# A change to a kernel

A Trainium2 kernel in Tile for eight cores. Each change is traced through the code before it is run; then its result is given, and at the end why.

## The inputs

From the reference program:

~~~python
kernel_name = 'mk_decoder_preln_d1_seqx_r4_25435a'
~~~

The reference program's inputs, by name, type and shape, before any split over the cores:

~~~text
x: bfloat16 [8, 512, 256]
ctx_1024: bfloat16 [8, 64, 256]
L0_attn_Wq: bfloat16 [256, 256]
L0_attn_bq: bfloat16 [256]
L0_attn_Wk: bfloat16 [256, 256]
L0_attn_bk: bfloat16 [256]
L0_attn_Wv: bfloat16 [256, 256]
L0_attn_bv: bfloat16 [256]
L0_attn_Wo: bfloat16 [256, 256]
L0_xattn_ln_gamma: bfloat16 [256]
L0_xattn_ln_beta: bfloat16 [256]
L0_xattn_w_q: bfloat16 [256, 1024]
L0_xattn_w_kv: bfloat16 [256, 2048]
L0_xattn_w_out: bfloat16 [1024, 256]
L0_xattn_b_out: bfloat16 [256]
L0_xattn_gate: bfloat16 [1]
L0_ffn_proj: bfloat16 [256, 16]
L0_ffn_C1: bfloat16 [16, 128]
L0_ffn_Win1: bfloat16 [257, 128]
L0_ffn_Wout1: bfloat16 [1024, 128]
L0_ffn_C2: bfloat16 [16, 128]
L0_ffn_Win2: bfloat16 [1025, 128]
L0_ffn_Wout2: bfloat16 [256, 128]
~~~

## The kernel

This version passes the check below. Lines that stand in the diff are not repeated here, as marked.

~~~python
import numpy as np
import ml_dtypes
import concourse.bass as bass
import concourse.tile as tile
from concourse import mybir
from concourse.kernels.custom_comms.mesh import tile_mesh_allgather_device
BF = mybir.dt.bfloat16
F32 = mybir.dt.float32
AF = mybir.ActivationFunctionType
OP = mybir.AluOpType
AX = mybir.AxisListType
def input_shard_spec():
    b = ("core_a", "core_b", "hbm")
    return {"x": (b, None, None), "ctx_1024": (b, None, None)}
# ... lines 15 to 39 stand in the diff
    V, S, G, T, SP = nc.vector, nc.scalar, nc.gpsimd, nc.tensor, nc.sync
    x_in = ins["x"]
    out = outs[0]
    cb_np, cf_np = _consts()
    cb_d = nc.inline_tensor(cb_np, name="cb_c")
    cf_d = nc.inline_tensor(cf_np, name="cf_c")
    from contextlib import ExitStack
# ... lines 47 to 140 stand in the diff
            for i, s in enumerate(src):
                V.bn_stats(st[:, i, :], s)
                V.bn_aggr(mv[:, i, :], st[:, i, :])
            lr = wp.tile([128, n], F32, name=name + "lr")
            r = wp.tile([128, n], F32, name=name + "r")
# ... lines 146 to 342 stand in the diff
            mv = wp.tile([128, 2], F32, name="gmv")
            V.bn_stats(st[:], lg[:])
            V.bn_aggr(mv[:], st[:])
            lr = wp.tile([128, 1], F32, name="glr")
            rh = wp.tile([128, 1], F32, name="grh")
            S.activation(lr[:], mv[:, 1:2], AF.Ln, bias=epsc(1e-5))
            S.activation(rh[:], lr[:], AF.Exp, scale=-0.5, bias=epsc(float(-np.log(2.0))))
            so = wp.tile([128, 16], F32, name="so")
            tmp = wp.tile([128, 16], F32, name="gtmp")
            V.max(so[:, 0:8], lg[:])
            V.match_replace(tmp[:], so[:, 0:8], lg[:], -3.0e38)
            V.max(so[:, 8:16], tmp[:])
            zz = wp.tile([128, 32], F32, name="zz")
            zu = wp.tile([128, 16], F32, name="zu")
            V.tensor_scalar(zz[:, 0:16], so[:], so[:, 0:1], rh[:], op0=OP.subtract, op1=OP.mult)
            V.tensor_scalar(zu[:], lg[:], so[:, 0:1], rh[:], op0=OP.subtract, op1=OP.mult)
            V.tensor_tensor(zz[:, 16:32], zz[:, 0:16], zz[:, 0:16], op=OP.mult)
            cs = wp.tile([128, 32], F32, name="cs")
            V.tensor_tensor_scan(cs[:], m32, zz[:], 0.0, op0=OP.mult, op1=OP.add)
            mean = wp.tile([128, 16], F32, name="mean")
            V.tensor_tensor(mean[:], cs[:, 0:16], invk, op=OP.mult)
            t = wp.tile([128, 16], F32, name="gt")
            V.tensor_tensor(t[:], cs[:, 0:16], mean[:], op=OP.mult)
            V.scalar_tensor_tensor(t[:], t[:], 1.0, cs[:, 16:32], op0=OP.add, op1=OP.subtract)
            dl = wp.tile([128, 16], F32, name="dl")
            V.scalar_tensor_tensor(dl[:], t[:], 0.0, invk, op0=OP.max, op1=OP.mult)
            dc = wp.tile([128, 16], F32, name="dc")
# ... lines 370 to 376 stand in the diff
            cnt = wp.tile([128, 1], F32, name="cnt")
            V.scalar_tensor_tensor(t[:], w[:], 0.0, dl[:], op0=OP.add, op1=OP.is_le, accum_out=cnt[:])
            tau = wp.tile([128, 16], F32, name="tau")
            V.tensor_tensor(tau[:], mean[:], sq[:], op=OP.subtract)
# ... lines 381 to 428 stand in the diff
~~~

## The check

Each version is built for the chip and then run in the instruction-level simulator with its race detector on. The run must end, and the outputs must be finite and agree with the reference within bounds. A version can fail by a data race, a semaphore race, a deadlock, NaN or inf, wrong values, a read of memory that it has not written, or a refusal by the build. The simulator fills memory that was never written with NaN and refuses most reads of bytes that still belong to an earlier tile. Tile gives a tile its slot at its first write; tiles of one tag take their slots in the order in which the code first writes them, while other ready work may be reordered; a deadlock over slots is found when the kernel is built. The race detector takes semaphore waits and drains, with what follows from them, as order. Queue order serves between TensorE's matmuls and transposes, except in the row-tile case below; on another engine it does not order a compute instruction's write after an earlier compute instruction's read, whatever the distance. It also counts as data races, when nothing orders them, two engines on one PSUM bank and 32-partition quadrant, reads included; two matmuls from different row tiles of one tiling mode into one bank and quadrant; and two Pool instructions in which different Q7 cores both read or both write the same 16 partitions, the cores being counted from each operand's start partition. A wait on an engine's compute instruction covers its earlier compute instructions. Most reads of SBUF or PSUM bytes last written under another tensor's name are refused, padding included.

## Change 1, to the kernel above

~~~diff
--- before.py
+++ after.py
@@ -15,25 +15,23 @@
 def _consts():
     bf = ml_dtypes.bfloat16
     ident = np.eye(128, dtype=np.float32)
-    blk = np.zeros((128, 2), np.float32)
-    blk[:64, 0] = 1.0
-    blk[64:, 1] = 1.0
+    blk = np.zeros((128, 8, 16), np.float32)
+    for hp in range(8):
+        blk[:64, hp, 2 * hp] = 1.0
+        blk[64:, hp, 2 * hp + 1] = 1.0
     sel = np.zeros((128, 8, 128), np.float32)
     for h in range(16):
         sel[h, h // 2, (h % 2) * 64 : (h % 2) * 64 + 64] = 1.0
-    cb = np.concatenate([ident, blk, sel.reshape(128, 1024)], axis=1).astype(bf)
+    cb = np.concatenate([ident, blk.reshape(128, 128), sel.reshape(128, 1024)], axis=1).astype(bf)
     invk = np.tile(1.0 / np.arange(1, 17, dtype=np.float32), (128, 1))
     kv = np.tile(np.arange(1, 17, dtype=np.float32), (128, 1))
     m32 = np.ones((128, 32), np.float32)
     m32[:, 0] = 0.0
     m32[:, 16] = 0.0
-    aug = np.zeros((128, 4), np.float32)
-    for j in range(4):
-        aug[32 * j + 16, 0] = 1.0
-        aug[32 * j + 17, 1] = 1.0
-        aug[32 * j + 16, 2] = -4.0e9
-        aug[32 * j + 17, 3] = -4.0e9
-    cf = np.concatenate([invk, kv, m32, aug], axis=1).astype(np.float32)
+    msk = np.ones((128, 2), np.float32)
+    msk[127, 0] = 0.0
+    msk[0, 1] = 0.0
+    cf = np.concatenate([invk, kv, m32, msk], axis=1).astype(np.float32)
     return cb, cf
 def kernel(tc, ins, outs):
     nc = tc.nc
@@ -47,94 +45,107 @@
     with ExitStack() as es:
         cp = es.enter_context(tc.tile_pool(name="const", bufs=1))
         wp = es.enter_context(tc.tile_pool(name="work", bufs=2))
-        ps = es.enter_context(tc.tile_pool(name="ps", bufs=3, space=bass.MemoryType.PSUM))
-        pm = es.enter_context(tc.tile_pool(name="pm", bufs=2, space=bass.MemoryType.PSUM))
+        ps = es.enter_context(tc.tile_pool(name="ps", bufs=2, space=bass.MemoryType.PSUM))
+        px_ = es.enter_context(tc.tile_pool(name="px", bufs=1, space=bass.MemoryType.PSUM))
+        pm = es.enter_context(tc.tile_pool(name="pm", bufs=1, space=bass.MemoryType.PSUM))
+        mt = pm.tile([128, 2, 256], F32, name="mt")
+        pvt = pm.tile([128, 3, 8, 17], F32, name="pvt")
         def const(shape, dt, name):
             return cp.tile(shape, dt, name=name)
         def slot():
             return ps.tile([128, 1024], F32, name="slot")
-        def misc(shape, dt=F32):
-            return pm.tile(shape, dt, name="misc")
+        def xslot(shape=(128, 1024), dt=F32):
+            return px_.tile(list(shape), dt, name="xslot")
+        turn = [0]
+        def misc(shape, dt=F32, k=None):
+            if k is None:
+                k = turn[0] = 1 - turn[0]
+            v = mt[:, k, :]
+            if dt == BF:
+                v = v.bitcast(BF)
+            n = int(np.prod(shape[1:]))
+            v = v[0 : shape[0], 0:n]
+            if len(shape) == 3:
+                v = v.rearrange("p (a b) -> p a b", a=shape[1])
+            return v
+        S.preload_act_table_set("natural_log_exp_and_others")
         x_sb = const([128, 4, 256], BF, "x_sb")
         xv = x_in[0].rearrange("(i p) e -> p i e", p=128)
-        cb = const([128, 128 + 2 + 1024], BF, "cb")
-        cf = const([128, 68], F32, "cf")
+        cb = const([128, 128 + 128 + 1024], BF, "cb")
+        cf = const([128, 66], F32, "cf")
         wqk = const([128, 2, 2, 256], BF, "wqk")
         rows = const([128, 128], BF, "rows")
-        G.memset(rows[:], 0.0)
-        SP.dma_start(out=x_sb[:, 0:2, :], in_=xv[:, 0:2, :])
-        S.dma_start(out=wqk[:, 0], in_=ins["L0_attn_Wq"].rearrange("(a p) e -> p a e", p=128))
-        SP.dma_start(out=x_sb[:, 2:4, :], in_=xv[:, 2:4, :])
-        S.dma_start(out=wqk[:, 1], in_=ins["L0_attn_Wk"].rearrange("(a p) e -> p a e", p=128))
-        G.dma_start(out=cb[:, 0:130], in_=cb_d[:, 0:130])
-        G.dma_start(out=cf[:], in_=cf_d[:, :])
+        rows2 = const([128, 128], BF, "rows2")
         wv = const([128, 2, 256], BF, "wv")
         wo = const([128, 2, 256], BF, "wo")
         bvb = const([128, 256], BF, "bvb")
+        ctx = const([64, 256], BF, "ctx")
+        wkv = const([128, 2, 2048], BF, "wkv")
+        wxq = const([128, 2, 1024], BF, "wxq")
+        wxo = const([128, 8, 256], BF, "wxo")
+        gb = const([128, 257], BF, "gb")
+        proj = const([128, 2, 16], BF, "proj")
+        c12 = const([16, 2, 128], BF, "c12")
+        win1 = const([128, 2, 128], BF, "win1")
+        wout1 = const([128, 8, 128], BF, "wout1")
+        win2 = const([128, 8, 128], BF, "win2")
+        wout2 = const([128, 2, 128], BF, "wout2")
+        wqkT = const([128, 2, 2, 16, 32], BF, "wqkT")
+        Vs = const([128, 4, 16, 17], BF, "Vs")
+        kvbd = const([128, 2, 8, 128], BF, "kvbd")
+        def two(n):
+            return ins[n].rearrange("(a p) e -> p a e", p=128)
+        V.memset(rows[:], 0.0)
+        V.memset(wqkT[:], 0.0)
+        V.memset(rows2[:], 0.0)
+        V.memset(Vs[:, :, :, 16:17], 1.0)
         rv = rows.rearrange("p (j d) -> p j d", j=4)
-        SP.dma_start(out=rv[0:4, :, 0:16], in_=ins["L0_attn_bq"].rearrange("(g j d) -> g j d", g=4, j=4))
-        SP.dma_start(out=rv[4:8, :, 0:16], in_=ins["L0_attn_bk"].rearrange("(g j d) -> g j d", g=4, j=4))
-        SP.dma_start(out=rows[8:10, :], in_=ins["L0_xattn_ln_gamma"].rearrange("(a p) -> a p", a=2))
-        SP.dma_start(out=rows[10:12, :], in_=ins["L0_xattn_ln_beta"].rearrange("(a p) -> a p", a=2))
-        SP.dma_start(out=rows[12:13, :], in_=ins["L0_ffn_Win1"][256:257, :])
-        SP.dma_start(out=rows[13:14, :], in_=ins["L0_ffn_Win2"][1024:1025, :])
-        S.dma_start(out=wv[:], in_=ins["L0_attn_Wv"].rearrange("(a p) e -> p a e", p=128))
+        SP.dma_start(out=x_sb[:, 0:2, :], in_=xv[:, 0:2, :])
+        G.dma_start(out=cb[:, 0:128], in_=cb_d[:, 0:128])
+        SP.dma_start(out=x_sb[:, 2:4, :], in_=xv[:, 2:4, :])
+        SP.dma_start(out=wqk[:, 1], in_=two("L0_attn_Wk"))
+        SP.dma_start(out=wqk[:, 0], in_=two("L0_attn_Wq"))
+        G.dma_start(out=rv[0:4, :, 0:16], in_=ins["L0_attn_bq"].rearrange("(g j d) -> g j d", g=4, j=4))
+        G.dma_start(out=rv[4:8, :, 0:16], in_=ins["L0_attn_bk"].rearrange("(g j d) -> g j d", g=4, j=4))
+        SP.dma_start(out=wv[:], in_=two("L0_attn_Wv"))
         G.dma_start(out=bvb[:], in_=ins["L0_attn_bv"][:].unsqueeze(0).broadcast_to([128, 256]))
-        S.dma_start(out=wo[:], in_=ins["L0_attn_Wo"].rearrange("(a p) e -> p a e", p=128))
-        ctx = const([64, 256], BF, "ctx")
+        G.dma_start(out=cf[:], in_=cf_d[:, :])
+        SP.dma_start(out=wo[:], in_=two("L0_attn_Wo"))
         SP.dma_start(out=ctx[:], in_=ins["ctx_1024"][0])
-        wkv = const([128, 2, 2048], BF, "wkv")
-        SP.dma_start(out=wkv[:], in_=ins["L0_xattn_w_kv"].rearrange("(a p) e -> p a e", p=128))
-        wxq = const([128, 2, 1024], BF, "wxq")
-        SP.dma_start(out=wxq[:], in_=ins["L0_xattn_w_q"].rearrange("(a p) e -> p a e", p=128))
-        wxo = const([128, 8, 256], BF, "wxo")
-        SP.dma_start(out=wxo[:], in_=ins["L0_xattn_w_out"].rearrange("(a p) e -> p a e", p=128))
-        gb = const([128, 257], BF, "gb")
+        SP.dma_start(out=wkv[:], in_=two("L0_xattn_w_kv"))
+        SP.dma_start(out=wxq[:], in_=two("L0_xattn_w_q"))
+        SP.dma_start(out=wxo[:], in_=two("L0_xattn_w_out"))
+        G.memset(kvbd[:, 0], 0.0)
+        G.memset(kvbd[:, 1], 0.0)
+        G.dma_start(out=rows2[0:2, :], in_=ins["L0_xattn_ln_gamma"].rearrange("(a p) -> a p", a=2))
+        G.dma_start(out=rows2[2:4, :], in_=ins["L0_xattn_ln_beta"].rearrange("(a p) -> a p", a=2))
+        G.dma_start(out=rows2[4:5, :], in_=ins["L0_ffn_Win1"][256:257, :])
+        G.dma_start(out=rows2[5:6, :], in_=ins["L0_ffn_Win2"][1024:1025, :])
         G.dma_start(out=gb[:, 0:256], in_=ins["L0_xattn_b_out"][:].unsqueeze(0).broadcast_to([128, 256]))
         G.dma_start(out=gb[:, 256:257], in_=ins["L0_xattn_gate"][:].unsqueeze(0).broadcast_to([128, 1]))
-        G.dma_start(out=cb[:, 130:], in_=cb_d[:, 130:])
-        proj = const([128, 2, 16], BF, "proj")
-        G.dma_start(out=proj[:], in_=ins["L0_ffn_proj"].rearrange("(a p) e -> p a e", p=128))
-        c12 = const([128, 2, 128], BF, "c12")
-        G.memset(c12[:], 0.0)
-        G.dma_start(out=c12[0:16, 0, :], in_=ins["L0_ffn_C1"][:, :])
-        G.dma_start(out=c12[0:16, 1, :], in_=ins["L0_ffn_C2"][:, :])
-        win1 = const([128, 2, 128], BF, "win1")
+        G.dma_start(out=cb[:, 128:], in_=cb_d[:, 128:])
+        SP.dma_start(out=proj[:], in_=two("L0_ffn_proj"))
+        SP.dma_start(out=c12[:, 0, :], in_=ins["L0_ffn_C1"][:, :])
+        SP.dma_start(out=c12[:, 1, :], in_=ins["L0_ffn_C2"][:, :])
         SP.dma_start(out=win1[:], in_=ins["L0_ffn_Win1"][0:256, :].rearrange("(a p) r -> p a r", p=128))
-        wout1 = const([128, 8, 128], BF, "wout1")
-        SP.dma_start(out=wout1[:], in_=ins["L0_ffn_Wout1"].rearrange("(a p) r -> p a r", p=128))
-        win2 = const([128, 8, 128], BF, "win2")
+        SP.dma_start(out=wout1[:], in_=two("L0_ffn_Wout1"))
         SP.dma_start(out=win2[:], in_=ins["L0_ffn_Win2"][0:1024, :].rearrange("(a p) r -> p a r", p=128))
-        wout2 = const([128, 2, 128], BF, "wout2")
-        SP.dma_start(out=wout2[:], in_=ins["L0_ffn_Wout2"].rearrange("(a p) r -> p a r", p=128))
+        SP.dma_start(out=wout2[:], in_=two("L0_ffn_Wout2"))
         ident = cb[:, 0:128]
-        blk = cb[:, 128:130]
-        sel = cb[:, 130:].rearrange("p (a c) -> p a c", a=8)
+        blk = cb[:, 128:256].rearrange("p (a c) -> p a c", a=8)
+        sel = cb[:, 256:].rearrange("p (a c) -> p a c", a=8)
         invk = cf[:, 0:16]
         kvec = cf[:, 16:32]
         m32 = cf[:, 32:64]
-        aug = cf[:, 64:68]
-        wqkT = const([128, 2, 2, 16, 32], BF, "wqkT")
-        G.memset(wqkT[:], 0.0)
-        Vs = const([128, 4, 16, 17], BF, "Vs")
-        G.memset(Vs[:], 1.0)
-        kvbd = const([128, 2, 8, 128], BF, "kvbd")
-        G.memset(kvbd[:], 0.0)
-        rpad = [const([128, 128], BF, f"rpad{i}") for i in range(2)]
-        apad = [const([128, 128], BF, f"apad{i}") for i in range(2)]
-        for t in rpad + apad:
-            G.memset(t[:], 0.0)
-        S.preload_act_table_set("natural_log_exp_and_others")
-        for w in range(2):
-            for ec in range(2):
-                p = misc([128, 256], BF)
-                for fc in range(2):
-                    T.transpose(p[:, fc * 128 : fc * 128 + 128], wqk[:, w, fc, ec * 128 : ec * 128 + 128], ident)
-                S.copy(wqkT[:, w, ec, :, 0:16], p.rearrange("p (h d) -> p h d", h=16))
-        pr = misc([128, 128], BF)
-        T.transpose(pr[:], rows[:], ident)
-        cols = const([128, 14], F32, "cols")
-        S.copy(cols[:], pr[:, 0:14])
+        _eps = {}
+        def epsc(v):
+            if v not in _eps:
+                t = const([128, 1], F32, f"eps{len(_eps)}")
+                V.memset(t[:], v)
+                _eps[v] = t
+            return _eps[v][:]
+        for v in (1e-5, 1e-10, float(-np.log(2.0))):
+            epsc(v)
         def stats(src, n, name, eps, scale=1.0, lnb=0.0):
             st = wp.tile([128, n, 6], F32, name=name + "st")
             mv = wp.tile([128, n, 2], F32, name=name + "mv")
@@ -146,197 +157,220 @@
             S.activation(lr[:], mv[:, :, 1], AF.Ln, bias=epsc(eps), scale=scale)
             S.activation(r[:], lr[:], AF.Exp, scale=-0.5, bias=lnb)
             return mv, r
-        _eps = {}
-        def epsc(v):
-            if v not in _eps:
-                t = const([128, 1], F32, f"eps{len(_eps)}")
-                V.memset(t[:], v)
-                _eps[v] = t
-            return _eps[v][:]
-        for v in (1e-5, 1e-10, float(-np.log(2.0))):
-            epsc(v)
-        mv0, r0 = stats([x_sb[:, i, :] for i in range(4)], 4, "ln0", 1e-5)
         xnT = const([128, 2, 512], BF, "xnT")
-        for i in range(4):
-            xn = wp.tile([128, 256], BF, name="xn")
-            V.tensor_scalar(xn[:], x_sb[:, i, :], mv0[:, i, 0:1], r0[:, i : i + 1], op0=OP.subtract, op1=OP.mult)
-            p = misc([128, 2, 128], BF)
-            for ec in range(2):
-                T.transpose(p[:, ec, :], xn[:, ec * 128 : ec * 128 + 128], ident)
-            if i % 2 == 0:
-                S.copy(xnT[:, :, i * 128 : i * 128 + 128], p[:])
+        cols = const([128, 8], F32, "cols")
+        for h in range(2):
+            mv0, r0 = stats([x_sb[:, 2 * h + i, :] for i in range(2)], 2, "ln0", 1e-5)
+            p = misc([128, 2, 256], BF)
+            for i in range(2):
+                xn = wp.tile([128, 256], BF, name="xn")
+                V.tensor_scalar(xn[:], x_sb[:, 2 * h + i, :], mv0[:, i, 0:1], r0[:, i : i + 1], op0=OP.subtract, op1=OP.mult)
+                for ec in range(2):
+                    T.transpose(p[:, ec, i * 128 : i * 128 + 128], xn[:, ec * 128 : ec * 128 + 128], ident)
+            V.tensor_copy(xnT[:, :, h * 256 : h * 256 + 256], p[:])
+        def wT(w):
+            for ec in range(2):
+                p = misc([128, 256], BF)
+                for fc in range(2):
+                    T.transpose(p[:, fc * 128 : fc * 128 + 128], wqk[:, w, fc, ec * 128 : ec * 128 + 128], ident)
+                S.copy(wqkT[:, w, ec, :, 0:16], p.rearrange("p (h d) -> p h d", h=16))
+        wT(1)
+        pr = misc([128, 8], BF)
+        T.transpose(pr[:], rows[0:8, :], ident[0:8, 0:8])
+        V.tensor_copy(cols[:], pr[:])
+        wT(0)
+        QT = const([128, 4, 4, 128], BF, "QT")
+        KT = const([128, 4, 512], BF, "KT")
+        def kproj(g, eng):
+            p = slot() if g % 2 == 0 else xslot()
+            for ec in range(2):
+                T.matmul(p[:, 0:512], lhsT=wqkT[:, 1, ec, 4 * g : 4 * g + 4, :].rearrange("p h d -> p (h d)"), rhs=xnT[:, ec, :], start=ec == 0, stop=ec == 1)
+            if eng == 0:
+                S.activation(KT[:, g, :], p[:, 0:512], AF.Identity, bias=cols[:, 4 + g : 5 + g])
             else:
-                V.tensor_copy(xnT[:, :, i * 128 : i * 128 + 128], p[:])
-        QT = const([128, 4, 512], BF, "QT")
-        KT = const([128, 4, 512], BF, "KT")
-        for g in range(4):
-            for w, dst in ((1, KT), (0, QT)):
-                p = misc([128, 512])
-                for ec in range(2):
-                    T.matmul(p[:], lhsT=wqkT[:, w, ec, 4 * g : 4 * g + 4, :].rearrange("p h d -> p (h d)"), rhs=xnT[:, ec, :], start=ec == 0, stop=ec == 1)
-                bcol = cols[:, (4 if w else 0) + g : (4 if w else 0) + g + 1]
-                if w:
-                    S.activation(dst[:, g, :], p[:], AF.Identity, bias=bcol)
-                else:
-                    V.tensor_scalar(dst[:, g, :], p[:], bcol, None, op0=OP.add)
-                c0 = 0 if w == 0 else 511
-                c1 = 511 if w == 0 else 0
-                a0 = 0 if w == 0 else 2
-                V.tensor_scalar(dst[:, g, c0 : c0 + 1], dst[:, g, c0 : c0 + 1], aug[:, a0 : a0 + 1], None, op0=OP.add)
-                V.tensor_scalar(dst[:, g, c1 : c1 + 1], dst[:, g, c1 : c1 + 1], aug[:, a0 + 1 : a0 + 2], None, op0=OP.add)
-        def transp4(src, dst, eng):
+                V.tensor_scalar(KT[:, g, :], p[:, 0:512], cols[:, 4 + g : 5 + g], None, op0=OP.add)
+        def qproj(i):
+            p = xslot()
+            for g in range(4):
+                for ec in range(2):
+                    T.matmul(p[:, g * 128 : g * 128 + 128], lhsT=wqkT[:, 0, ec, 4 * g : 4 * g + 4, :].rearrange("p h d -> p (h d)"), rhs=xnT[:, ec, i * 128 : i * 128 + 128], start=ec == 0, stop=ec == 1)
+            V.tensor_tensor(QT[:, i], p[:, 0:512].rearrange("p (g q) -> p g q", g=4), cols[:, 0:4].unsqueeze(2).broadcast_to([128, 4, 128]), op=OP.add)
+        kproj(0, 0)
+        qproj(0)
+        kproj(1, 1)
+        def transp4(src, dst):
             p = misc([128, 2, 256], BF)
             for ec in range(2):
                 for fc in range(2):
                     T.transpose(p[:, ec, fc * 128 : fc * 128 + 128], src[:, fc, ec * 128 : ec * 128 + 128], ident)
-            eng(dst, p[:])
+            V.tensor_copy(dst, p[:])
         wvT = const([128, 2, 256], BF, "wvT")
-        transp4(wv, wvT[:], V.tensor_copy)
-        for kt in range(4):
-            p = misc([128, 256])
-            for ec in range(2):
-                T.matmul(p[:], lhsT=xnT[:, ec, kt * 128 : kt * 128 + 128], rhs=wvT[:, ec, :], start=ec == 0, stop=ec == 1)
-            V.tensor_tensor(Vs[:, kt, :, 0:16], p.rearrange("p (h d) -> p h d", h=16), bvb.rearrange("p (h d) -> p h d", h=16), op=OP.add)
+        def vproj():
+            transp4(wv, wvT[:])
+            for kt in range(4):
+                p = misc([128, 256])
+                for ec in range(2):
+                    T.matmul(p[:], lhsT=xnT[:, ec, kt * 128 : kt * 128 + 128], rhs=wvT[:, ec, :], start=ec == 0, stop=ec == 1)
+                V.tensor_tensor(Vs[:, kt, :, 0:16], p.rearrange("p (h d) -> p h d", h=16), bvb.rearrange("p (h d) -> p h d", h=16), op=OP.add)
+        atts = {}
         def sa(i):
-            att = wp.tile([128, 256], BF, name="att")
-            for g in range(4):
-                sl = [slot(), slot()]
+            att = wp.tile([128, 256], BF, name="att", bufs=4)
+            atts[i] = att
+            pend = []
+            def pv(u, P):
+                g, hf = u // 2, u % 2
+                o = pvt[:, (2 * i + g // 2) % 3]
+                for j2 in range(2):
+                    h8 = 4 * (g % 2) + 2 * hf + j2
+                    for kt in range(4):
+                        T.matmul(o[:, h8, :], lhsT=P[:, j2, kt, :], rhs=Vs[:, kt, 8 * (g // 2) + h8, :], start=kt == 0, stop=kt == 3)
+                if u % 4 == 3:
+                    gp = g // 2
+                    r = wp.tile([128, 8], F32, name="sar")
+                    V.reciprocal(r[:], o[:, :, 16])
+                    V.tensor_tensor(
+                        att[:, gp * 128 : gp * 128 + 128].rearrange("p (j d) -> p j d", j=8),
+                        o[:, :, 0:16],
+                        r[:].unsqueeze(2).broadcast_to([128, 8, 16]),
+                        op=OP.mult,
+                    )
+            for u in range(8):
+                g, hf = u // 2, u % 2
+                sl = slot()
                 for kt in range(4):
-                    for j in range(4):
+                    for j2 in range(2):
+                        j = 2 * hf + j2
                         T.matmul(
-                            sl[j // 2][:, (j % 2) * 512 + kt * 128 : (j % 2) * 512 + kt * 128 + 128],
+                            sl[:, j2 * 512 + kt * 128 : j2 * 512 + kt * 128 + 128],
                             lhsT=KT[32 * j : 32 * j + 32, g, kt * 128 : kt * 128 + 128],
-                            rhs=QT[32 * j : 32 * j + 32, g, i * 128 : i * 128 + 128],
+                            rhs=QT[32 * j : 32 * j + 32, i, g, :],
                             start=True, stop=True,
                         )
-                P = wp.tile([128, 4, 4, 128], BF, name="P", bufs=3)
-                for a in range(2):
-                    S.activation(P[:, 2 * a : 2 * a + 2].rearrange("p a b c -> p (a b c)"), sl[a][:], AF.Exp, scale=0.25)
-                o = misc([128, 4, 17])
-                for j in range(4):
-                    for kt in range(4):
-                        T.matmul(o[:, j, :], lhsT=P[:, j, kt, :], rhs=Vs[:, kt, 4 * g + j, :], start=kt == 0, stop=kt == 3)
-                r = wp.tile([128, 4], F32, name="sar")
-                V.reciprocal(r[:], o[:, :, 16])
-                V.tensor_tensor(
-                    att[:, g * 64 : g * 64 + 64].rearrange("p (j d) -> p j d", j=4),
-                    o[:, :, 0:16],
-                    r[:].unsqueeze(2).broadcast_to([128, 4, 16]),
-                    op=OP.mult,
-                )
-            return att
+                P = wp.tile([128, 2, 4, 128], BF, name="P", bufs=4)
+                S.activation(P.rearrange("p a b c -> p (a b c)"), sl[:], AF.Exp, scale=0.25)
+                if i == 0:
+                    G.tensor_scalar(P[:, :, 3, 0:1], P[:, :, 3, 0:1], cf[:, 64:65], None, op0=OP.mult)
+                if i == 3:
+                    G.tensor_scalar(P[:, :, 0, 127:128], P[:, :, 0, 127:128], cf[:, 65:66], None, op0=OP.mult)
+                if pend:
+                    pv(*pend.pop())
+                pend.append((u, P))
+                yield u
+            pv(*pend.pop())
         woT = const([128, 2, 256], BF, "woT")
         Gm = const([128, 2, 1024], BF, "Gm")
         U = const([128, 8, 256], BF, "U")
         wout1T = const([128, 1024], BF, "wout1T")
         wout2T = const([128, 256], BF, "wout2T")
         bt = const([128, 256], F32, "bt")
+        cols2 = const([128, 6], F32, "cols2")
         def precompute():
-            transp4(wo, woT[:], V.tensor_copy)
+            transp4(wo, woT[:])
+            ctxT = const([128, 2, 64], BF, "ctxT")
+            p = misc([128, 2, 64], BF)
+            for ec in range(2):
+                T.transpose(p[:, ec, :], ctx[:, ec * 128 : ec * 128 + 128], ident[0:64, 0:64])
+            V.tensor_copy(ctxT[:], p[:])
+            yield
+            p = xslot((128, 2, 8, 64))
+            for w in range(2):
+                for hp in range(8):
+                    for ec in range(2):
+                        T.matmul(p[:, w, hp, :], lhsT=wkv[:, ec, w * 1024 + hp * 128 : w * 1024 + hp * 128 + 128], rhs=ctxT[:, ec, :], start=ec == 0, stop=ec == 1)
+            for a in range(2):
+                V.tensor_copy(kvbd[64 * a : 64 * a + 64, :, :, 64 * a : 64 * a + 64], p[64 * a : 64 * a + 64])
+            yield
+            wxqT = const([128, 8, 256], BF, "wxqT")
+            p = xslot((128, 8, 256), BF)
+            for hp in range(8):
+                for ec in range(2):
+                    T.transpose(p[:, hp, ec * 128 : ec * 128 + 128], wxq[:, ec, hp * 128 : hp * 128 + 128], ident)
+            V.tensor_copy(wxqT[:], p[:])
+            yield
+            for ec in range(2):
+                p = xslot((128, 8, 128))
+                for hp in range(8):
+                    T.matmul(p[:, hp, :], lhsT=wxqT[:, hp, ec * 128 : ec * 128 + 128], rhs=kvbd[:, 0, hp, :], start=True, stop=True)
+                V.tensor_copy(Gm[:, ec, :], p.rearrange("p a b -> p (a b)"))
+                yield
             e2 = const([128, 1], F32, "e2")
             th = const([128, 1], F32, "th")
             S.activation(e2[:], gb[:, 256:257], AF.Exp, scale=2.0)
             V.tensor_scalar(e2[:], e2[:], 1.0, None, op0=OP.add)
             V.reciprocal(e2[:], e2[:])
             V.tensor_scalar(th[:], e2[:], -2.0, 1.0, op0=OP.mult, op1=OP.add)
-            V.tensor_scalar(bt[:], gb[:, 0:256], th[:], None, op0=OP.mult)
-            ctxT = const([128, 2, 64], BF, "ctxT")
-            p = misc([128, 2, 64], BF)
-            for ec in range(2):
-                T.transpose(p[:, ec, :], ctx[:, ec * 128 : ec * 128 + 128], ident[0:64, 0:64])
-            V.tensor_copy(ctxT[:], p[:])
-            for w in range(2):
-                p = misc([128, 8, 64])
-                for hp in range(8):
-                    for ec in range(2):
-                        T.matmul(p[:, hp, :], lhsT=wkv[:, ec, w * 1024 + hp * 128 : w * 1024 + hp * 128 + 128], rhs=ctxT[:, ec, :], start=ec == 0, stop=ec == 1)
-                for a in range(2):
-                    V.tensor_copy(kvbd[64 * a : 64 * a + 64, w, :, 64 * a : 64 * a + 64], p[64 * a : 64 * a + 64])
-            wxqT = const([128, 8, 256], BF, "wxqT")
-            for q in range(4):
-                p = misc([128, 2, 2, 128], BF)
-                for h2 in range(2):
-                    for ec in range(2):
-                        hp = 2 * q + h2
-                        T.transpose(p[:, h2, ec, :], wxq[:, ec, hp * 128 : hp * 128 + 128], ident)
-                V.tensor_copy(wxqT[:, 2 * q : 2 * q + 2, :], p.rearrange("p a b c -> p a (b c)"))
-            for ec in range(2):
-                for q in range(2):
-                    p = misc([128, 4, 128])
-                    for h4 in range(4):
-                        hp = 4 * q + h4
-                        T.matmul(p[:, h4, :], lhsT=wxqT[:, hp, ec * 128 : ec * 128 + 128], rhs=kvbd[:, 0, hp, :], start=True, stop=True)
-                    V.tensor_copy(Gm[:, ec, q * 512 : q * 512 + 512], p.rearrange("p a b -> p (a b)"))
-            for q in range(4):
-                p = misc([128, 2, 256])
-                for h2 in range(2):
-                    T.matmul(p[:, h2, :], lhsT=kvbd[:, 1, 2 * q + h2, :], rhs=wxo[:, 2 * q + h2, :], start=True, stop=True)
-                V.tensor_scalar(U[:, 2 * q : 2 * q + 2, :], p[:], th[:], None, op0=OP.mult)
+            G.tensor_scalar(bt[:], gb[:, 0:256], th[:], None, op0=OP.mult)
             for q in range(2):
-                p = misc([128, 4, 128], BF)
-                for o4 in range(4):
-                    T.transpose(p[:, o4, :], wout1[:, 4 * q + o4, :], ident)
-                V.tensor_copy(wout1T[:, q * 512 : q * 512 + 512], p.rearrange("p a b -> p (a b)"))
-            p = misc([128, 2, 128], BF)
+                p = xslot((128, 4, 256))
+                for h4 in range(4):
+                    T.matmul(p[:, h4, :], lhsT=kvbd[:, 1, 4 * q + h4, :], rhs=wxo[:, 4 * q + h4, :], start=True, stop=True)
+                V.tensor_scalar(U[:, 4 * q : 4 * q + 4, :], p[:], th[:], None, op0=OP.mult)
+                yield
+            pr = misc([128, 6], BF)
+            T.transpose(pr[:], rows2[0:6, :], ident[0:6, 0:6])
+            V.tensor_copy(cols2[:], pr[:])
+            p = xslot((128, 10, 128), BF)
+            for o8 in range(8):
+                T.transpose(p[:, o8, :], wout1[:, o8, :], ident)
             for o2 in range(2):
-                T.transpose(p[:, o2, :], wout2[:, o2, :], ident)
-            V.tensor_copy(wout2T[:], p.rearrange("p a b -> p (a b)"))
-        def ln_T(src, eps, scale, dst, name, affine):
+                T.transpose(p[:, 8 + o2, :], wout2[:, o2, :], ident)
+            V.tensor_copy(wout1T[:], p[:, 0:8, :].rearrange("p a b -> p (a b)"))
+            V.tensor_copy(wout2T[:], p[:, 8:10, :].rearrange("p a b -> p (a b)"))
+            yield
+        def ln_T(k, src, eps, scale, dst, name, affine):
             mv, r = stats([src[:]], 1, name, eps, scale)
             z = wp.tile([128, 256], BF, name=name + "z")
             V.tensor_scalar(z[:], src[:], mv[:, 0, 0:1], r[:, 0:1], op0=OP.subtract, op1=OP.mult)
-            p = misc([128, 2, 128], BF)
+            p = misc([128, 2, 128], BF, k)
             for ec in range(2):
                 T.transpose(p[:, ec, :], z[:, ec * 128 : ec * 128 + 128], ident)
             if affine:
                 for ec in range(2):
-                    V.tensor_scalar(dst[:, ec, :], p[:, ec, :], cols[:, 8 + ec : 9 + ec], cols[:, 10 + ec : 11 + ec], op0=OP.mult, op1=OP.add)
+                    V.tensor_scalar(dst[:, ec, :], p[:, ec, :], cols2[:, ec : 1 + ec], cols2[:, 2 + ec : 3 + ec], op0=OP.mult, op1=OP.add)
             else:
                 V.tensor_copy(dst[:], p[:])
+        last_act = {}
         def xa(i, att):
-            p = misc([128, 2, 128], BF)
+            p = misc([128, 2, 128], BF, i % 2)
             for fc in range(2):
                 T.transpose(p[:, fc, :], att[:, fc * 128 : fc * 128 + 128], ident)
             attT = wp.tile([128, 2, 128], BF, name="attT")
             V.tensor_copy(attT[:], p[:])
-            y = misc([128, 256])
+            y = misc([128, 256], F32, i % 2)
             for fc in range(2):
                 T.matmul(y[:], lhsT=attT[:, fc, :], rhs=woT[:, fc, :], start=fc == 0, stop=fc == 1)
             x1 = wp.tile([128, 256], F32, name="x1")
             V.tensor_tensor(x1[:], y[:], x_sb[:, i, :], op=OP.add)
             x2T = wp.tile([128, 2, 128], BF, name="x2T")
-            ln_T(x1, 1e-10, 1.0 + 1e-5, x2T, "l1", True)
+            ln_T(i % 2, x1, 1e-10, 1.0 + 1e-5, x2T, "l1", True)
             x1b = wp.tile([128, 256], F32, name="x1b")
             G.tensor_tensor(x1b[:], x1[:], bt[:], op=OP.add)
-            s = slot()
+            s = xslot()
             for hp in range(8):
                 for ec in range(2):
                     T.matmul(s[:, hp * 128 : hp * 128 + 128], lhsT=Gm[:, ec, hp * 128 : hp * 128 + 128], rhs=x2T[:, ec, :], start=ec == 0, stop=ec == 1)
             px = wp.tile([128, 8, 128], BF, name="px")
             S.activation(px.rearrange("p a b -> p (a b)"), s[:], AF.Exp, scale=0.125)
-            den = misc([128, 16])
+            den = misc([16, 128], F32, i % 2)
             for hp in range(8):
-                T.matmul(den[:, 2 * hp : 2 * hp + 2], lhsT=px[:, hp, :], rhs=blk, start=True, stop=True)
-            rp = rpad[i % 2]
-            with nc.allow_low_precision(reason="softmax weights are bf16"):
-                V.reciprocal(rp[:, 0:16], den[:])
-            pt = misc([128, 128], BF)
-            T.transpose(pt[:], rp[:], ident)
-            rT = wp.tile([128, 128], BF, name="rT")
-            V.tensor_copy(rT[:], pt[:])
-            rb = slot()
+                T.matmul(den[:], lhsT=blk[:, hp, :], rhs=px[:, hp, :], start=hp == 0, stop=hp == 7)
+            ld = wp.tile([16, 128], F32, name="ld")
+            rT = wp.tile([16, 128], BF, name="rT")
+            S.activation(ld[:], den[:], AF.Ln)
+            S.activation(rT[:], ld[:], AF.Exp, scale=-1.0)
+            rb = xslot()
             for hp in range(8):
-                T.matmul(rb[:, hp * 128 : hp * 128 + 128], lhsT=sel[:, hp, :], rhs=rT[:], start=True, stop=True)
+                T.matmul(rb[:, hp * 128 : hp * 128 + 128], lhsT=sel[0:16, hp, :], rhs=rT[:], start=True, stop=True)
             pn = wp.tile([128, 8, 128], BF, name="pn")
             V.tensor_tensor(pn.rearrange("p a b -> p (a b)"), px.rearrange("p a b -> p (a b)"), rb[:], op=OP.mult)
-            y = misc([128, 256])
+            y = misc([128, 256], F32, i % 2)
             for hp in range(8):
                 T.matmul(y[:], lhsT=pn[:, hp, :], rhs=U[:, hp, :], start=hp == 0, stop=hp == 7)
             x2 = wp.tile([128, 256], F32, name="x2", bufs=4)
             V.tensor_tensor(x2[:], y[:], x1b[:], op=OP.add)
             xfT = wp.tile([128, 2, 128], BF, name="xfT", bufs=4)
-            ln_T(x2, 1e-5, 1.0, xfT, "l2", False)
-            lg = misc([128, 16])
+            ln_T(i % 2, x2, 1e-5, 1.0, xfT, "l2", False)
+            lg = misc([128, 16], F32, i % 2)
             for ec in range(2):
                 T.matmul(lg[:], lhsT=xfT[:, ec, :], rhs=proj[:, ec, :], start=ec == 0, stop=ec == 1)
             st = wp.tile([128, 6], F32, name="gst")
@@ -370,7 +404,7 @@
             V.tensor_scalar(dc[:], dl[:], 1e-18, None, op0=OP.max)
             S.activation(dc[:], dc[:], AF.Ln)
             sq = wp.tile([128, 16], F32, name="sq")
-            S.activation(sq[:], dc[:], AF.Exp, scale=0.5)
+            last_act[i] = S.activation(sq[:], dc[:], AF.Exp, scale=0.5)
             w = wp.tile([128, 16], F32, name="gw")
             V.tensor_tensor(w[:], mean[:], zz[:, 0:16], op=OP.subtract)
             V.tensor_tensor(w[:], w[:], w[:], op=OP.mult)
@@ -381,48 +415,67 @@
             ts = wp.tile([128, 1], F32, name="ts")
             V.scalar_tensor_tensor(w[:], kvec, cnt[:], tau[:], op0=OP.is_equal, op1=OP.mult, accum_out=ts[:])
             V.tensor_scalar(zu[:], zu[:], ts[:], 0.0, op0=OP.subtract, op1=OP.max)
-            ap = apad[i % 2]
-            V.tensor_tensor(ap[:, 0:16], zu[:], zu[:], op=OP.mult)
-            pt = misc([128, 128], BF)
+            ap = wp.tile([128, 16], BF, name="ap")
+            V.tensor_tensor(ap[:], zu[:], zu[:], op=OP.mult)
+            pt = misc([16, 128], BF, i % 2)
             T.transpose(pt[:], ap[:], ident)
-            aT = wp.tile([128, 128], BF, name="aT")
+            aT = wp.tile([16, 128], BF, name="aT")
             V.tensor_copy(aT[:], pt[:])
-            g12 = misc([128, 2, 128])
+            g12 = misc([128, 2, 128], F32, i % 2)
             for k in range(2):
                 T.matmul(g12[:, k, :], lhsT=c12[:, k, :], rhs=aT[:], start=True, stop=True)
             g12s = wp.tile([128, 2, 128], F32, name="g12s", bufs=4)
             V.tensor_copy(g12s[:], g12[:])
-            zw = misc([128, 128])
+            zw = misc([128, 128], F32, i % 2)
             for ec in range(2):
                 T.matmul(zw[:], lhsT=win1[:, ec, :], rhs=xfT[:, ec, :], start=ec == 0, stop=ec == 1)
             z1 = wp.tile([128, 128], BF, name="z1", bufs=4)
-            V.scalar_tensor_tensor(z1[:], zw[:], cols[:, 12:13], g12s[:, 0, :], op0=OP.add, op1=OP.mult)
+            V.scalar_tensor_tensor(z1[:], zw[:], cols2[:, 4:5], g12s[:, 0, :], op0=OP.add, op1=OP.mult)
             return x2, z1, g12s
         mine = const([128, 4, 256], BF, "mine")
         def ffn(i, x2, z1, g12s):
-            h = slot()
+            h = xslot()
             for oc in range(8):
                 T.matmul(h[:, oc * 128 : oc * 128 + 128], lhsT=wout1T[:, oc * 128 : oc * 128 + 128], rhs=z1[:], start=True, stop=True)
             hs = wp.tile([128, 8, 128], BF, name="hs")
             S.activation(hs.rearrange("p a b -> p (a b)"), h[:], AF.Gelu)
-            z2p = misc([128, 128])
+            z2p = misc([128, 128], F32, i % 2)
             for oc in range(8):
                 T.matmul(z2p[:], lhsT=win2[:, oc, :], rhs=hs[:, oc, :], start=oc == 0, stop=oc == 7)
             z2 = wp.tile([128, 128], BF, name="z2")
-            V.scalar_tensor_tensor(z2[:], z2p[:], cols[:, 13:14], g12s[:, 1, :], op0=OP.add, op1=OP.mult)
-            op = misc([128, 256])
+            V.scalar_tensor_tensor(z2[:], z2p[:], cols2[:, 5:6], g12s[:, 1, :], op0=OP.add, op1=OP.mult)
+            op = misc([128, 256], F32, i % 2)
             T.matmul(op[:], lhsT=z2[:], rhs=wout2T[:], start=True, stop=True)
             V.tensor_tensor(mine[:, i, :], op[:], x2[:], op=OP.add)
-        st = {}
-        att = sa(0)
-        precompute()
-        st[0] = xa(0, att)
+        pre = precompute()
+        for u in sa(0):
+            if u == 0:
+                vproj()
+            if u in (1, 3):
+                kproj(2 + u // 2, 1)
+            if u == 5:
+                qproj(1)
+            if u >= 2:
+                next(pre, None)
+        for _ in pre:
+            pass
+        qproj(2)
+        qproj(3)
+        st = {0: xa(0, atts[0])}
         for i in range(1, 4):
-            att = sa(i)
-            st[i] = xa(i, att)
+            for _ in sa(i):
+                pass
+            st[i] = xa(i, atts[i])
+        every = const([128, 4, 8, 256], BF, "every")
+        with tc.issue_after(last_act[3].ins):
+            for i in range(4):
+                ffn(i, *st[i])
+        with tc.collective(replica_groups=[list(range(8))], shared_outs=[every[:, i] for i in range(4)], sems=4) as cc:
+            for i in range(4):
+                cc.remote_dma_broadcast_einops(every[:, i], mine[:, i], remote_sem=cc.sems[i], repeat="R p f -> S p R f")
+            for i in range(4):
+                cc.wait_inc(cc.sems[i], 16, acquire=[every[:, i]])
         for i in range(4):
-            ffn(i, *st[i])
-        every = const([128, 8, 1024], BF, "every")
-        tile_mesh_allgather_device(tc, every[:], mine.rearrange("p i e -> p (i e)"), "R p f -> S p R f", replica_groups=[list(range(8))])
-        for r in range(8):
-            (SP if r % 2 == 0 else S).dma_start(out=out[r].rearrange("(i p) e -> p i e", p=128), in_=every[:, r, :].rearrange("p (i e) -> p i e", i=4))
+            ov = out[:, i * 128 : i * 128 + 128, :].rearrange("r p e -> p r e")
+            SP.dma_start(out=ov[:, 0:4], in_=every[:, i, 0:4])
+            SP.dma_start(out=ov[:, 4:8], in_=every[:, i, 4:8])
~~~

### Trace

1. Hunks in order.
 - `_consts`: `blk` becomes [128,8,16], `aug` goes, `msk` [128,2] comes; `cb` has 1280 columns, `cf` 66.
 - Pools: `ps` bufs 2, new `px` bufs 1, `pm` bufs 1 with `mt` and `pvt`; `misc` becomes a view of `mt`.
 - Loads are reordered, memsets move to `V`, `rows2` and `cols2` are new, `c12` shrinks to 16 partitions.
 - LN, projections, `sa` (now a generator) and `precompute` (also a generator) are rewritten; masking moves to `P` on Pool.
 - `xa`: a `den` of [16,128], Ln/Exp for the reciprocal, fixed halves `i % 2`.
 - Tail: `issue_after`, then `tc.collective` with four semaphores, then per-`i` stores.

2. PSUM space. `slot` is 4096 B, 2 banks, times 2 = 4. `xslot` has a maximum of 4096 B: (128,2,8,64) F32, (128,8,256) BF and (128,4,256) F32 are all 4096, and (128,10,128) BF is 2560. That is 2 banks. `mt` is 2·256·4 = 2048 B, one bank; `pvt` is 3·8·17·4 = 1632 B, one bank. The sum is 8 of 8.

3. Does any matmul cross a bank? In `xslot` the strides are 256, 512 or 1024 B, all dividing 2048; in the 10-wide transpose tile, index 8 starts at 2048. In `pvt` everything lies below 1632. The largest `misc` is [128,2,256] BF, 512 elements in a 1024 B half. None crosses.

4. Two halves of `mt` share a bank, and a `start=True` clears the whole bank's written-bits. Can one half's group be cut by the other's? In code order each group is contiguous: `vproj`'s `p` ec 0,1; `y` fc 0,1 and, later in `xa`, hp 0..7; `den` hp 0..7; `lg`, `zw` ec 0,1; `z2p` oc 0..7. Generators yield only between complete groups. `mt` is one tensor, so its accesses are tracked per bank, and TensorE pairs on it keep queue order. The same holds for `pvt`, whose kt 0..3 run is unbroken per `h8`. No open group is cleared.

5. Engine conflicts on those banks. `S.copy` in `wT`, DVE copies and PE writes all meet in `mt`. The Trainium skill's PSUM page makes any two engines in one bank and quadrant a collision, reads included. All these accesses are to the one tile `mt` (or `pvt`), where same-bank pairs on two engines are serialized. It costs overlap, not order.

6. Row tiles in scores. `lhsT=KT[32 * j : ...]` with `j = 2 * hf + j2` writes `sl` at `j2 * 512`, one bank per row tile. At u=0, tiles 0 and 1 take banks 0 and 1 of a slot; at u=1, tiles 2 and 3 take the other slot. When a slot returns with another row tile, its first write waits for the Exp that read it, and that Exp waited for the matmuls. K=64, 16, 8 and 6 operands elsewhere start at partition 0, like the full-height ones. No pair of different row tiles is loose in one bank.

7. Loop trips of `sa(0)`. Before it: `kproj(0)`, `qproj(0)`, `kproj(1)`. u=0 writes scores and P and yields; `vproj()` fills `Vs[..., 0:16]`, column 16 being set by `V.memset(Vs[:, :, :, 16:17], 1.0)`. At u=1 `pv(0)` runs, after `Vs`. Then `kproj(2)` (2+1//2 = 2), read first at u=4; at u=3 `kproj(3)`, read at u=6; at u=5 `qproj(1)`, with `qproj(2)` and `qproj(3)` before `sa(1)`. After u=7 the final `pv` runs. `precompute` gets six `next` calls and the drain finishes it before `xa(0)`. Every read has an earlier writer.

8. `pv` indexing. u=0..3 gives `h8` = 0,1 / 2,3 / 4,5 / 6,7, all eight columns of `o` before `V.reciprocal(r[:], o[:, :, 16])` at u=3. The head is 8·(g//2)+h8, the same as 4g+j. The region is (2i+gp)%3: 0,1,2,0,...; its reuse follows the DVE reads through the tile's tracking.

9. Is the mask equal to the old one? Old: query 0 with key 511, and query 511 with key 0, got −4e9. New: for i=0, kt=3, column 0 is multiplied by `cf[:,64]`, zero at partition 127, key 384+127 = 511. For i=3, kt=0, column 127 is multiplied by `cf[:,65]`, zero at partition 0. Exp was taken of ordinary scores, so no inf meets the zero. The operands are SBUF, legal for Pool, and `pv` is emitted one unit later, after these writes. KT and QT rows 16..31 are zero because `wqkT` and `rows` are memset.

10. `den`: `blk[:, hp, :]` [128,16] against `px[:, hp, :]`, accumulated over hp, gives head 2hp from partitions 0..63 and 2hp+1 from the rest. `rT` = exp(−ln den) is the reciprocal. `sel[0:16, hp]` with `rT` [16,128] spreads it back. The shapes match, and the old padding tiles `rpad` and `apad` are no longer read.

11. New names. `rows2[0:6]` is filled by the gamma, beta and two bias DMAs; `cols2` 0..1 gamma, 2..3 beta, 4 and 5 the biases, matching their readers. `kvbd` is zeroed by Pool before the DVE diagonal copies. `c12` is fully written. `th` and `bt` are written before `xa`. `pr` transposes use 8 and 6 columns, even counts, so the paired 2-byte writes land properly.

12. Slots. `xslot` has one buffer: each tile is written, read by one engine and done before the next is first written in code order; in `xa`, `s` ends at the Exp to `px`, then `rb` begins, with no read of `s` later. `slot` alternates with `kproj(2)` in code order. `x2`, `z1`, `g12s`, `att` have bufs 4 for four trips; `P` has 4 with at most two pending. No cycle appears.

13. `issue_after(last_act[3].ins)` only pushes the ffn's ACT work behind an earlier ACT instruction. That instruction does not depend on `ffn`, so no loop arises; it keeps Gelu after the Ln/Exp set.

14. The collective. `every[:, i]` [128,8,256] receives `mine[:, i]` from eight ranks; each `i` has its own semaphore, so different increments cannot fill one wait. Is 16 the full count? A broadcast spread over 16 engines to 8 receivers would give 2 per sender and 8·2 = 16, but the builder's increment per destination is not printed, and the Trainium skill does not say. Stores name `acquire=[every[:, i]]` regions and follow the wait. `ov[:, 0:4]` is [128,4,256], equal to `every[:, i, 0:4]`. A printed fault is not visible.

15. Weighing. The riskiest access is the direct broadcast with `cc.wait_inc(cc.sems[i], 16, acquire=[every[:, i]])`; its four separate semaphores and named acquire close the visible part, the count resting on the library. Next is the shared `mt` bank, closed by contiguous groups and per-bank order in one tensor. Nothing traced fails, so the forecast is that it passes.

Verdict before the run: it passes the check (chance of passing: 75 in 100).

### Result

The version passed the check.

## Why change 1 passed

A near version read memory that it had not written, or went out of bounds:

~~~text
concourse.bass_interp.WorkerFailure: Worker process crashed during simulation: 1 (exit code 1), 2 (exit code 1), 3 (exit code 1), 4 (exit code 1), 5 (exit code 1), 6 (exit code 1), 7 (exit code 1), 8 (exit code 1)
Worker 1 raised RuntimeError: Attempt to read data for sbuf tensor Vs_133 (id: 27) accessed memory that's partially uninitialized
(The other workers' errors are in this exception's `raised`, and on stderr.)
~~~

From that version to this one:

~~~diff
--- before.py
+++ after.py
@@ -217,38 +217,45 @@
             att = wp.tile([128, 256], BF, name="att", bufs=4)
             atts[i] = att
-            for gp in range(2):
-                o = pvt[:, (2 * i + gp) % 3]
-                for g in (2 * gp, 2 * gp + 1):
-                    for hf in range(2):
-                        sl = slot()
-                        for kt in range(4):
-                            for j2 in range(2):
-                                j = 2 * hf + j2
-                                T.matmul(
-                                    sl[:, j2 * 512 + kt * 128 : j2 * 512 + kt * 128 + 128],
-                                    lhsT=KT[32 * j : 32 * j + 32, g, kt * 128 : kt * 128 + 128],
-                                    rhs=QT[32 * j : 32 * j + 32, i, g, :],
-                                    start=True, stop=True,
-                                )
-                        P = wp.tile([128, 2, 4, 128], BF, name="P", bufs=4)
-                        S.activation(P.rearrange("p a b c -> p (a b c)"), sl[:], AF.Exp, scale=0.25)
-                        if i == 0:
-                            G.tensor_scalar(P[:, :, 3, 0:1], P[:, :, 3, 0:1], cf[:, 64:65], None, op0=OP.mult)
-                        if i == 3:
-                            G.tensor_scalar(P[:, :, 0, 127:128], P[:, :, 0, 127:128], cf[:, 65:66], None, op0=OP.mult)
-                        for j2 in range(2):
-                            h8 = 4 * (g % 2) + 2 * hf + j2
-                            for kt in range(4):
-                                T.matmul(o[:, h8, :], lhsT=P[:, j2, kt, :], rhs=Vs[:, kt, 8 * gp + h8, :], start=kt == 0, stop=kt == 3)
-                        yield
-                r = wp.tile([128, 8], F32, name="sar")
-                V.reciprocal(r[:], o[:, :, 16])
-                V.tensor_tensor(
-                    att[:, gp * 128 : gp * 128 + 128].rearrange("p (j d) -> p j d", j=8),
-                    o[:, :, 0:16],
-                    r[:].unsqueeze(2).broadcast_to([128, 8, 16]),
-                    op=OP.mult,
-                )
-            yield
+            pend = []
+            def pv(u, P):
+                g, hf = u // 2, u % 2
+                o = pvt[:, (2 * i + g // 2) % 3]
+                for j2 in range(2):
+                    h8 = 4 * (g % 2) + 2 * hf + j2
+                    for kt in range(4):
+                        T.matmul(o[:, h8, :], lhsT=P[:, j2, kt, :], rhs=Vs[:, kt, 8 * (g // 2) + h8, :], start=kt == 0, stop=kt == 3)
+                if u % 4 == 3:
+                    gp = g // 2
+                    r = wp.tile([128, 8], F32, name="sar")
+                    V.reciprocal(r[:], o[:, :, 16])
+                    V.tensor_tensor(
+                        att[:, gp * 128 : gp * 128 + 128].rearrange("p (j d) -> p j d", j=8),
+                        o[:, :, 0:16],
+                        r[:].unsqueeze(2).broadcast_to([128, 8, 16]),
+                        op=OP.mult,
+                    )
+            for u in range(8):
+                g, hf = u // 2, u % 2
+                sl = slot()
+                for kt in range(4):
+                    for j2 in range(2):
+                        j = 2 * hf + j2
+                        T.matmul(
+                            sl[:, j2 * 512 + kt * 128 : j2 * 512 + kt * 128 + 128],
+                            lhsT=KT[32 * j : 32 * j + 32, g, kt * 128 : kt * 128 + 128],
+                            rhs=QT[32 * j : 32 * j + 32, i, g, :],
+                            start=True, stop=True,
+                        )
+                P = wp.tile([128, 2, 4, 128], BF, name="P", bufs=4)
+                S.activation(P.rearrange("p a b c -> p (a b c)"), sl[:], AF.Exp, scale=0.25)
+                if i == 0:
+                    G.tensor_scalar(P[:, :, 3, 0:1], P[:, :, 3, 0:1], cf[:, 64:65], None, op0=OP.mult)
+                if i == 3:
+                    G.tensor_scalar(P[:, :, 0, 127:128], P[:, :, 0, 127:128], cf[:, 65:66], None, op0=OP.mult)
+                if pend:
+                    pv(*pend.pop())
+                pend.append((u, P))
+                yield u
+            pv(*pend.pop())
         woT = const([128, 2, 256], BF, "woT")
         Gm = const([128, 2, 1024], BF, "Gm")
@@ -441,6 +448,15 @@
             T.matmul(op[:], lhsT=z2[:], rhs=wout2T[:], start=True, stop=True)
             V.tensor_tensor(mine[:, i, :], op[:], x2[:], op=OP.add)
-        from itertools import zip_longest
-        for _ in zip_longest(sa(0), (f() for f in (lambda: kproj(2, 1), vproj, lambda: kproj(3, 1), lambda: qproj(1))), precompute()):
+        pre = precompute()
+        for u in sa(0):
+            if u == 0:
+                vproj()
+            if u in (1, 3):
+                kproj(2 + u // 2, 1)
+            if u == 5:
+                qproj(1)
+            if u >= 2:
+                next(pre, None)
+        for _ in pre:
             pass
         qproj(2)
~~~

The change could most easily have broken at the first read of `Vs`. Before `vproj()`, only `V.memset(Vs[:, :, :, 16:17], 1.0)` has written that tile; columns 0 to 15 come from `V.tensor_tensor(Vs[:, kt, :, 0:16], ...)`.

The near version shows the fault. Its `sa` multiplied `P` by `Vs` before its first `yield`, while `zip_longest` advanced `sa(0)` first in each round. Round 1 ran `sa` and `kproj(2, 1)`. `vproj` was the second callable, so it came after two units had already read `Vs`. In code order the reads preceded the writer, so there was no earlier write of columns 0 to 15 to depend on. The message matches: `Vs_133` was "partially uninitialized", with column 16 set and the rest not. The message does not name the instruction, but the printed code reads `Vs` only as the `rhs` of the matmuls into `o`, and in the near version the first of these stand before `vproj` in code order.

Two changes fix it. Unit 0 only appends to `pend`, so its `pv` runs inside unit 1, after `yield u`. The driver runs `vproj()` at `if u == 0:`, between those two points. All four `kt` blocks are therefore written before the first `pv`.

The other late producers also come early enough: `kproj(2)` at u=1 for u=4, and `kproj(3)` at u=3 for u=6.

The deciding rule, that unwritten memory may as a rule not be read, comes from the check and the message.

On a chip. No chip run of this version is shown, and a pass in the simulator leaves that open.

The trace in hindsight. The forecast was right. Step 7 decided it: "At u=1 `pv(0)` runs, after `Vs`", and its `kproj` and `qproj` positions recount correctly.

Step 1 is false in "memsets move to `V`": `G.memset(kvbd[:, 0], 0.0)` and `G.memset(kvbd[:, 1], 0.0)` stay on Pool, as step 11 itself says.

Step 14 left the count of 16 open. It follows from how this push counts: here the `repeat=` push into the SBUF tile `every` adds 2 per sender to each receiver's semaphore, so eight senders make 16, and the reads of the `acquire=` buffers wait for it. The pass agrees. Step 15 ranked this broadcast and `mt` as riskiest, although the near version broke at `Vs`.

To carry over. When generators interleave producers with a consumer in program order, list for each unit which tiles it reads before its `yield` and confirm that the driver has already run their writers. A memset of one column does not make the rest of the tile written.
